# A change to a kernel

A Trainium2 kernel in raw Bass. Each change is traced through the code before it is run; then its result is given, and at the end why.

## The inputs

From the reference program:

~~~python
kernel_name = 'mk_audio_tower_d1_tok_audfeat1024_r4_504683'
~~~

The reference program's inputs, by name, type and shape:

~~~text
x: float32 [8, 750, 256]
L0_tok_ln_gamma: float32 [512]
L0_tok_ln_beta: float32 [512]
L0_tok_W: float32 [256, 512]
L0_tok_b: float32 [256]
L0_attn_W_in: float32 [768, 256]
L0_attn_W_out: float32 [256, 256]
L0_attn_conv_w: float32 [256, 1, 4]
L0_attn_conv_b: float32 [256]
L0_attn_A_log: float32 [32, 256]
L0_attn_D_param: float32 [256]
L0_ffn_Wg: float32 [256, 8]
L0_ffn_bg: float32 [8]
L0_ffn_W1: float32 [8, 256, 1024]
L0_ffn_b1: float32 [8, 1024]
L0_ffn_W2: float32 [8, 1024, 256]
L0_ffn_b2: float32 [8, 256]
~~~

## The kernel

This version passes the check below. Parts that the changes do not touch are left out, as marked.

~~~python
import numpy as np
import concourse.bass as bass
from concourse import mybir
from contextlib import ExitStack
F32 = mybir.dt.float32
F16 = mybir.dt.float16
BF16 = mybir.dt.bfloat16
ALU = mybir.AluOpType
ACT = mybir.ActivationFunctionType
AX = mybir.AxisListType
RADD = bass.bass_isa.ReduceOp.add
NB = 8
D = 256
RF = 2
T = 375
NT, P = 3, 125
DH = D // 128
FK = D * RF // 128
# ... lines 19 to 26 stand in the diff
HJ = H // 128
STEPS = E * HJ
KC = 4
EPS = 1e-5
XS = 2.0 ** 11
WCAP = 2.0 ** 14
ZR = 2
# ... lines 34 to 43 stand in the diff
    return AT_SCAN + (n * SCAN_STEPS) // NS
def at_pair(p):
    return AT_SCAN + (p * SCAN_STEPS) // NP
# ... lines 47 to 55 left out
def build(nc, x, tok_w, tok_b, chan, win, wout, bg, w1, w2, b2, out):
    with ExitStack() as ctx:
        def sb(name, shape, dt=F32):
            return ctx.enter_context(nc.sbuf_tensor(name, shape, dt))
        def sem(name):
            return ctx.enter_context(nc.semaphore(name))
# ... lines 62 to 68 stand in the diff
        chan_s = sb("chan_s", [128, chan.shape[1]])
        view, at = {}, 0
        for name, dims in CHAN.items():
            width = int(np.prod(dims))
            view[name] = chan_s[:, at:at + width]
            if len(dims) > 1:
                view[name] = view[name].rearrange("p (a b) -> p a b", a=dims[0])
# ... lines 76 to 82 stand in the diff
        ssr = sb("ssr", [128, 3, E])
        s_w = sb("s_w", [128, 2, E])
        i_w = sb("i_w", [128, 2, E])
        fb = sb("fb", [128, E])
        ih = sb("ih", [128, E])
        sh = sb("sh", [128, E])
        zs = sb("zs", [128, E])
        hb_s = sb("hb_s", [128, E, HJ])
        dsc = sb("dsc", [128, E])
# ... lines 92 to 113 stand in the diff
        mv = sb("mv", [P, NT, 2])
        ve = sb("ve", [P, NT])
        rs = sb("rs", [P, NT])
        gz = sb("gz", [P, NT, E])
# ... lines 118 to 146 stand in the diff
            base_ready gsc_ready x2hi_ready x2lo_ready gcur_ready act_step dve_step hpad_zeroed
            z_ready relu_done lo_done mm2_done evac_done acc_step acc_done acc_init out_done
            sq_done scale_done ws_ready wlo_done wscale_step hscale_ready ab_done dve_passed pool_passed""".split()
# ... lines 150 to 163 stand in the diff
                  (b2_s, b2)]
        wbc_v = win[:, 2 * D:2 * D + 2 * NS].rearrange("(k p) (g n) -> p k g n", p=128, g=2)
# ... lines 166 to 192 stand in the diff
            sp.wait_ge(S["out_done"], 16 * (NB + 1))
        @block.tensor
        def _(pe):
            mm = nc.tensor.matmul
            def transposes(dst, src, k, width):
                for j in range(NT):
                    last = nc.tensor.transpose(dst[0:width, j * P:(j + 1) * P],
                                               src[:, j, k * 128:k * 128 + width], ident[0:P, 0:P])
                return last
            def token_major(name, src, parts, w, bank):
                for j in range(NT):
                    b, cols = rows(j)
                    for k in range(parts):
                        last = mm(M[0:P, bank + b, cols], src[:, k, j * P:(j + 1) * P], w[:, k, :],
# ... lines 207 to 233 stand in the diff
                    for g in range(2):
                        for k in range(DH):
                            last = mm(M[0:96, g, 0:T], wbc_s[:, k, g, :, :].rearrange("p r n -> p (r n)"), xT1[:, k, :], start=(k == 0), stop=(k == DH - 1))
                    last.then_inc(S["bc_psum"], 1)
# ... lines 238 to 248 stand in the diff
                if s == AT_GATE:
                    pe.wait_ge(S["xT2_ready"], b + 1)
                    for j in range(NT):
                        for k in range(DH):
                            last = mm(M[0:P, 0, j * E:(j + 1) * E], xT2[:, k, j * P:(j + 1) * P], wg_s[:, k, :],
                                      start=(k == 0), stop=(k == DH - 1))
                    last.then_inc(S["gate_psum"], 1)
                if s == AT_WT:
                    pe.wait_ge(S["gw_ready"], b + 1)
                    transposes(M[:, 1, :], gw, 0, E).then_inc(S["gwt_psum"], 1)
# ... lines 259 to 280 left out
            def first(f, s):
                e, j = s // HJ, s % HJ
                pe.wait_ge(S["relu_done"], STEPS * f + s + 1)
                n = 0
                for k in range(DH):
                    for wp, xp in ((0, 0), (0, 1), (1, 0)):
                        n += 1
                        last = mm(Z[:, s % ZR, 0:T], w1p[wp][:, e, k, j * 128:(j + 1) * 128], x2[xp][:, k, :],
                                  start=(n == 1), stop=(n == 3 * DH))
                last.then_inc(S["z_ready"], 1)
# ... lines 291 to 297 stand in the diff
                    for n, (hq, wp) in enumerate(((0, 0), (0, 1), (1, 0))):
                        last = mm(O[:, b, cols], hp[hq][:, s % HR, t * P:t * P + 128], w2p[wp][:, e, j, :],
                                  start=(j == 0 and n == 0 and t != 1), stop=(j == HJ - 1 and n == 2),
                                  skip_group_check=True)
                last.then_inc(S["mm2_done"], 1)
            def experts(f, s):
                first(f, s)
                if s < LAG:
                    return
                if s % HJ == LAG and s > HJ:
                    return
                if s % HJ == LAG + 1 and s > HJ:
                    second(f, s - LAG - 1)
                second(f, s - LAG)
            def tail(f):
# ... lines 313 to 326 stand in the diff
            tail(NB - 1)
        @block.scalar
# ... lines 329 to 368 stand in the diff
                if s == AT_GATE + 1:
                    act.wait_ge(S["gz_ready"], b + 1)
                    fn(gz[:, :, :], gz[:, :, :], ACT.Exp, scale=-1.0).then_inc(S["ge_ready"], 1)
            def next_rows(b):
                wait(act, "z_ready", STEPS * b)
# ... lines 374 to 380 stand in the diff
                e, j = s // HJ, s % HJ
                act.wait_ge(S["z_ready"], STEPS * f + s + 1)
                act.wait_ge(S["lo_done"], STEPS * f + s + 1)
                args = dict(bias=hb_s[:, e, j:j + 1], scale=zs[:, e:e + 1])
                fn(h32[:, s % HR, :], Z[:, s % ZR, 0:T], ACT.Relu, **args)
                act.wait_ge(S["mm2_done"], STEPS * f + s + 1)
# ... lines 387 to 398 stand in the diff
                    evacuate(f, s // HJ - 1)
            def split_weights(t):
                e, kind = t // 2, t % 2
                r = raw[t % SR]
                hi = (w1p if kind == 0 else w2p)[0][:, e, :, :].rearrange("p a b -> p (a b)")
                act.wait_ge(raw_in[t % SR], 16 * (t // SR + 1))
                fn(hi, r, ACT.Square, accum_out=ssq[:, kind, e:e + 1]).then_inc(S["sq_done"], 1)
                if t > 0:
                    scale_weights(t - 1)
            def scale_weights(t):
                e, kind = t // 2, t % 2
                r = raw[t % SR]
                hi = (w1p if kind == 0 else w2p)[0][:, e, :, :].rearrange("p a b -> p (a b)")
                act.wait_ge(S["scale_done"], t + 1)
                fn(hi, r, ACT.Copy, scale=s_w[:, kind, e:e + 1])
                fn(r, r, ACT.Copy, scale=s_w[:, kind, e:e + 1]).then_inc(S["ws_ready"], 1)
            nc.scalar.preload_act_table_set("natural_log_exp_and_others")
            act.sem_inc(S["relu_done"], ZR)
            act.sem_inc(S["evac_done"], 1)
            act.wait_ge(S["const_in"], N_CONST)
# ... lines 419 to 426 stand in the diff
            act.wait_ge(S["wlo_done"], 2 * E)
            next_rows(0)
# ... lines 429 to 442 stand in the diff
        @block.vector
# ... lines 444 to 450 stand in the diff
                    ins.then_inc(S["dve_step"], 1)
                    count[0] += 1
# ... lines 453 to 459 stand in the diff
                    dve.sem_inc(S["dve_passed"], 1)
                    for j in range(NT):
# ... lines 462 to 492 stand in the diff
                    for h in range(DH):
                        if k == 0:
                            n = step(v.tensor_scalar(u[:, h, :], up0[:, h, 0:T], cw_s[:, h, 0:1], cb_s[:, h:h + 1],
# ... lines 496 to 523 left out
                def scan(n):
                    dve.wait_ge(S["row_used"], ROWS * b + ROW_AT[0, n] + 1)
                    dve.wait_ge(S["decay_ready"], NS * b + n + 1)
                    flat = hs[:, n % SL, :, :].rearrange("p h t -> p (h t)")
                    v.tensor_tensor_scan(flat, decay[:, n % DR, :, :].rearrange("p h t -> p (h t)"), flat,
                                         0.0, ALU.mult, ALU.add).then_inc(S["scan_done"], 1)
                def weigh(n):
                    k = ROW_AT[1, n]
                    dve.wait_ge(S["row_ready"], ROWS * b + k + 1)
                    dve.wait_ge(S["scan_done"], NS * b + n + 1)
                    v.tensor_tensor(hs[:, n % SL, :, :], hs[:, n % SL, :, :],
                                    M[:, k % RR, 0:T].unsqueeze(1).broadcast_to([128, DH, T]),
# ... lines 536 to 554 stand in the diff
                dve.wait_ge(S["y_added"], (NP - 1) * (b + 1))
                for h in range(DH):
# ... lines 557 to 568 stand in the diff
                                       in1=bg_s[:, :].unsqueeze(1).broadcast_to([P, NT, E]),
                                       op0=ALU.mult, op1=ALU.add).then_inc(S["gz_ready"], 1)
# ... lines 571 to 573 left out
                v.scalar_tensor_tensor(out=gw[:, :, :], in0=gz[:, :, :], scalar=0.5, in1=gz[:, :, :],
                                       op0=ALU.is_gt, op1=ALU.mult).then_inc(S["gw_ready"], 1)
# ... lines 576 to 584 left out
                for j0, w in ((0, 2), (2, 1)):
                    src = M[0:P, 2 + j0 // 2, 0:w * D].rearrange("p (j c) -> p j c", j=w)
                    last = v.tensor_tensor(h0[:, j0:j0 + w, :], src, h0[:, j0:j0 + w, :], ALU.add)
                last.then_inc(S["base_ready"], 1)
                dve.wait_ge(S["x2hi_ready"], b + 1)
                v.tensor_tensor(x2[1], xT2[:, :, :], x2[0], ALU.subtract).then_inc(S["x2lo_ready"], 1)
                per_batch["steps"] = count[0]
            dve.wait_ge(S["ident_ready"], 1)
            for r in range(3):
# ... lines 594 to 602 stand in the diff
            nstep = [0]
            def step(ins):
# ... lines 605 to 637 stand in the diff
                    pool.wait_ge(S["out_done"], 16 * f + 16)
                    pool.wait_ge(S["base_ready"], f + 1)
                    pool.sem_inc(S["pool_passed"], 1)
                    g.tensor_copy(acc, h0[:, :, :]).then_inc(S["acc_init"], 1)
                if s % HJ == LAG + 1 and s > HJ:
                    gather(f, s // HJ - 1)
            def weight_scale(t):
                e, kind = t // 2, t % 2
                one = lambda z, k: z[:, k, e:e + 1]
                pool.wait_ge(S["sq_done"], t + 1)
                step(g.partition_all_reduce(one(ssr, kind), one(ssq, kind), 128, RADD))
                step(g.tensor_scalar(one(ssr, kind), one(ssr, kind), WCAP ** -2, 1e-30, ALU.mult, ALU.add))
                step(g.tensor_tensor(one(i_w, kind), one(ssr, kind), one(exps, 1), ALU.pow))
                g.tensor_tensor(one(s_w, kind), one(ssr, kind), one(exps, 0), ALU.pow).then_inc(S["scale_done"], 1)
            def weight_low(t):
                e, kind = t // 2, t % 2
                hi, lo = [w[:, e, :, :].rearrange("p a b -> p (a b)") for w in (w1p if kind == 0 else w2p)]
                pool.wait_ge(S["ws_ready"], t + 1)
                g.tensor_tensor(lo, raw[t % SR], hi, ALU.subtract).then_inc(S["wlo_done"], 1)
            def hidden_scales():
                step(g.partition_all_reduce(ssr[:, 2, :], ssq[:, 2, :], 128, RADD))
                step(g.tensor_scalar(ssr[:, 2, :], ssr[:, 2, :], WCAP ** -2, 1e-30, ALU.mult, ALU.add))
                step(g.tensor_tensor(fb[:, :], ssr[:, 2, :], exps[:, 1, :], ALU.pow))
                step(g.tensor_scalar(ih[:, :], i_w[:, 0, :], 16.0, 1.0, ALU.mult, ALU.mult))
                step(g.tensor_tensor(ih[:, :], ih[:, :], fb[:, :], ALU.add))
                step(g.tensor_tensor(sh[:, :], ih[:, :], exps[:, 2, :], ALU.pow))
                step(g.tensor_tensor(zs[:, :], sh[:, :], i_w[:, 0, :], ALU.mult))
                step(g.tensor_scalar(zs[:, :], zs[:, :], 1.0 / XS, 1.0, ALU.mult, ALU.mult))
                step(g.tensor_tensor(hb_s[:, :, :], b1_s[:, :, :], sh[:, :].unsqueeze(2).broadcast_to([128, E, HJ]),
# ... lines 667 to 673 stand in the diff
            for n, value in enumerate((-0.5, 0.5, -1.0)):
                g.memset(exps[:, n, :], value).then_inc(S["ident_set"], 1)
            pool.wait_ge(S["ident_zero"], 1)
            pool.wait_ge(S["ident_set"], 3)
            g.affine_select(out=ident[:, :], in_=ident[:, :], compare_op=ALU.not_equal, fill=1.0, base=0,
# ... lines 679 to 686 stand in the diff
                        weight_low(s // 4 - 1)
            weight_low(2 * E - 1)
            pool.wait_ge(S["ab_done"], 1)
            hidden_scales()
            pool.wait_ge(S["wlo_done"], 2 * E)
# ... lines 692 to 702 stand in the diff
def kernel(**inputs):
# ... lines 704 to 734 left out
~~~

## The check

Each version is built for the chip and then run in the instruction-level simulator with its race detector on. The run must end, and the outputs must be finite and agree with the reference within bounds. A version can fail by a data race, a semaphore race, a deadlock, NaN or inf, wrong values, a read of memory that it has not written, or a refusal by the build. The simulator fills memory that was never written with NaN and refuses most reads of bytes that still belong to an earlier tile.

## Change 1, to the kernel above

~~~diff
--- before.py
+++ after.py
@@ -19,8 +19,8 @@
 NS = 32
 NP = NS // 2
 ROWS = 2 * NS
-RR = 4
-DR = 4
+RR = 3
+DR = 3
 SL = 3
 E = 8
 H = 1024
@@ -34,10 +34,10 @@
 HR = 4
 LAG = 2
 HW = 384
-SR = 3
-AT_T0, AT_TOK, AT_T1, AT_U, AT_DELTA, AT_BC = 3, 5, 9, 10, 11, 12
-AT_OUT, AT_T2, AT_GATE, AT_WT, AT_B2 = 58, 60, 61, 62, 63
-AT_SCAN, SCAN_STEPS = 13, 44
+SR = 2
+AT_BC = 1
+AT_SCAN, SCAN_STEPS = 4, 46
+AT_OUT, AT_T2, AT_GATE, AT_WT, AT_B2 = 52, 56, 58, 60, 62
 def at_row(k):
     return AT_SCAN + (k * SCAN_STEPS) // ROWS
 def at_state(n):
@@ -62,7 +62,6 @@
         ident = sb("ident", [128, 128])
         pick = sb("pick", [96, NS], BF16)
         tokw_s = sb("tokw_s", [128, FK, D])
-        tokb_s = sb("tokb_s", [P, D])
         win_s = sb("win_s", [128, DH, 2 * D])
         wbc_s = sb("wbc_s", [128, DH, 2, 3, NS])
         wout_s = sb("wout_s", [128, DH, D])
@@ -76,7 +75,10 @@
             at += width
         gam_s, bet_s, cw_s, cb_s, a_s, d_s, wg_s, b1_s = view.values()
         bg_s = sb("bg_s", [P, E])
-        b2_s = sb("b2_s", [E, D])
+        row_s = sb("row_s", [33, D])
+        b2_s = row_s[0:E, :]
+        tokb_s = row_s[32:33, :]
+        one = ident[32:33, 32:33]
         w1p = [sb(f"w1_{p}", [128, E, DH, H], F16) for p in ("hi", "lo")]
         w2p = [sb(f"w2_{p}", [128, E, HJ, D], F16) for p in ("hi", "lo")]
         ssq = sb("ssq", [128, 3, E])
@@ -92,22 +94,27 @@
         exps = sb("exps", [128, 3, E])
         nhalf = sb("nhalf", [P, NT])
         decay = sb("decay", [128, DR, DH, T])
-        x_tok = decay[:, :, :, :].rearrange("p a h t -> p (a h t)")[0:P, 0:NT * D * RF].rearrange(
-            "p (j c) -> p j c", j=NT)
-        mix = sb("mix", [128, 8 * T])
-        xT0 = mix[:, 0:FK * T].rearrange("p (k t) -> p k t", k=FK)
-        xh = mix[0:P, 0:NT * D].rearrange("p (j c) -> p j c", j=NT)
-        xT1 = mix[:, 4 * T:6 * T].rearrange("p (k t) -> p k t", k=DH)
-        bct = mix[0:96, 0:2 * T].rearrange("p (k t) -> p k t", k=2)
-        bcm = mix[0:96, 2 * T:3 * T].bitcast(BF16).rearrange("p (k t) -> p k t", k=2)
-        hs = mix[:, 0:SL * DH * T].rearrange("p (n h t) -> p n h t", n=SL, h=DH)
-        y = mix[:, 6 * T:8 * T].rearrange("p (h t) -> p h t", h=DH)
+        hs = sb("hs", [128, SL, DH, T])
+        y = sb("y", [128, DH, T])
         up0 = sb("up0", [128, DH, T + KC - 1])
+        part = up0[:, :, KC - 1:]
         u = sb("u", [128, DH, T])
         dl = sb("dl", [128, DH, T])
-        xT2 = sb("xT2", [128, DH, T])
-        part = [up0[:, :, 0:T], xT2[:, :, :]]
         h0 = sb("h0", [P, NT, D])
+        bct = hs[0:96, 0, :, :]
+        bcm = hs[0:96, 1, 0, :].bitcast(BF16).rearrange("p (k t) -> p k t", k=2)
+        xh = hs[0:P, 0:2, :, :].rearrange("p s h t -> p (s h t)")[:, 0:NT * D].rearrange("p (j c) -> p j c", j=NT)
+        xT2 = hs[:, 2, :, :]
+        x_tok = sb("x_tok", [P, D * RF])
+        xT0_f = sb("xT0", [128, FK * P])
+        xT0 = xT0_f[:, :].rearrange("p (k t) -> p k t", k=FK)
+        xh1 = xT0_f[0:P, 0:D]
+        h0n = sb("h0n", [P, NT, D])
+        xT1 = sb("xT1", [128, DH, T])
+        stn = sb("stn", [P, 2, 6])
+        mvn = sb("mvn", [P, 2, 2])
+        ven = sb("ven", [P, 2])
+        rsn = sb("rsn", [P, 2])
         bcf = sb("bcf", [96, T])
         bcs = bcf[:, :].bitcast(BF16).rearrange("p (g t) -> p g t", g=2)
         st = sb("st", [P, NT, 6])
@@ -118,29 +125,32 @@
         gw = sb("gw", [P, NT, E])
         gwt = bcf[0:E, :]
         gsc = sb("gsc", [P, NT, E])
-        fa = sb("fa", [128, SR * 2048])
+        FA = HR * T + NT * D + 2 * D + 2 * T + HR * HW
+        fa = sb("fa", [128, FA])
         raw = [fa[:, 2048 * n:2048 * (n + 1)] for n in range(SR)]
         h32 = fa[:, 0:HR * T].rearrange("p (r t) -> p r t", r=HR)
         o = HR * T
         acc = fa[0:P, o:o + NT * D].rearrange("p (j c) -> p j c", j=NT)
         o += NT * D
-        tmp = fa[0:P, o:o + NT * D].rearrange("p (j c) -> p j c", j=NT)
-        o += NT * D
+        tmp = fa[0:P, o:o + 2 * D].rearrange("p (j c) -> p j c", j=2)
+        o += 2 * D
         x2 = [fa[:, o + n * T:o + (n + 1) * T].bitcast(F16).rearrange("p (h t) -> p h t", h=DH)
               for n in range(2)]
         o += 2 * T
         hp = [fa[:, o + n * HR * HW // 2:o + (n + 1) * HR * HW // 2].bitcast(F16).rearrange(
             "p (r t) -> p r t", r=HR) for n in range(2)]
         o += HR * HW
-        assert o <= SR * 2048
+        assert o == FA and FA >= SR * 2048
         gcur = sb("gcur", [P, NT, E])
         M = ctx.enter_context(nc.psum_tensor("M", [128, 4, 512], F32))
         Z = ctx.enter_context(nc.psum_tensor("Z", [128, ZR, 512], F32))
+        X = M[:, RR, :]
         O = ctx.enter_context(nc.psum_tensor("O", [128, 2, 512], F32))
         def rows(tile):
             return tile // 2, slice((tile % 2) * D, (tile % 2) * D + D)
         names = """const_in tokw_in ident_zero ident_set ident_ready a_exp a_ready_neg b1sq_ready pool_step
-            x_in var_ready rstd_ready xhat0_ready xhat1_ready xhat2_ready xT0_psum xT0_act xT0_dve a_cleared
+            x_in var_ready rstd_ready xhat0_ready xhat1_ready xhat2_ready xT0_psum xT0_ready a_cleared
+            ahead_step xvar_ready xrstd_ready hvar_ready hrstd_ready h0n_ready beta_psum tokb_ready tokw_ready
             tok_psum h0_ready xT1_psum xT1_ready u_psum u_padded pad_zeroed delta_psum sp_ready delta_ready bc_psum
             bchi_ready bcs_ready decay_ready row_ready row_used scan_done part_ready y_added y_ready
             out_psum xT2_psum xT2_ready gate_psum gz_ready ge_ready gw_ready gwt_psum gwt_ready b2_psum
@@ -150,14 +160,14 @@
         S = {n: sem(n) for n in names}
         raw_in = [sem(f"raw_in{n}") for n in range(SR)]
         block = ctx.enter_context(nc.Block())
-        x_v = x.rearrange("b (j p r) c -> b p j (r c)", j=NT, p=P, r=RF)
+        x_v = x.rearrange("b (j p r) c -> b j p (r c)", j=NT, p=P, r=RF)
         out_v = out.rearrange("b (j p) c -> b p j c", j=NT, p=P)
         def wait(eng, name, value):
             if not isinstance(value, int) or value > 0:
                 eng.wait_ge(S[name], value)
         consts = [(chan_s, chan),
                   (tokw_s, tok_w.rearrange("(k p) n -> p k n", p=128)),
-                  (tokb_s, tok_b.partition_broadcast(P)),
+                  (tokb_s, tok_b.unsqueeze(0)),
                   (win_s, win[:, 0:2 * D].rearrange("(k p) n -> p k n", p=128)),
                   (wout_s, wout.rearrange("(k p) n -> p k n", p=128)),
                   (bg_s, bg.partition_broadcast(P)),
@@ -166,27 +176,38 @@
         N_CONST = 16 * (len(consts) + 6)
         @block.sync
         def _(sp):
-            sp.dma_start(x_tok, x_v[0]).then_inc(S["x_in"], 16)
+            def load_x(b, j):
+                wait(sp, "xT0_psum", NT * b + j)
+                sp.dma_start(x_tok[:, :], x_v[b, j]).then_inc(S["x_in"], 16)
+            def load_weights(t):
+                wait(sp, "wlo_done", t - SR + 1)
+                src = (w1[t // 2].rearrange("(k p) n -> p k n", p=128) if t % 2 == 0
+                       else w2[t // 2].rearrange("(j p) n -> p j n", p=128))
+                dst = raw[t % SR].rearrange("p (k n) -> p k n", k=DH if t % 2 == 0 else HJ)
+                sp.dma_start(dst, src).then_inc(raw_in[t % SR], 16)
+            def store(b):
+                sp.wait_ge(S["acc_done"], NT * E * (b + 1) + 2)
+                sp.dma_start(out_v[b], acc).then_inc(S["out_done"], 16)
+            load_x(0, 0)
             for n, (dst, src) in enumerate(consts):
                 sp.dma_start(dst[tuple(slice(None) for _ in dst.shape)], src).then_inc(S["const_in"], 16)
             for r in range(3):
                 for g in range(2):
                     sp.dma_start(wbc_s[:, :, g, r, :], wbc_v[:, :, g, :]).then_inc(S["const_in"], 16)
-            for t in range(2 * E):
-                wait(sp, "wlo_done", t - SR + 1)
-                src = (w1[t // 2].rearrange("(k p) n -> p k n", p=128) if t % 2 == 0
-                       else w2[t // 2].rearrange("(j p) n -> p j n", p=128))
-                dst = raw[t % SR].rearrange("p (k n) -> p k n", k=DH if t % 2 == 0 else HJ)
-                sp.dma_start(dst, src).then_inc(raw_in[t % SR], 16)
-            def load_x(b):
-                wait(sp, "scan_done", NS * b)
-                sp.dma_start(x_tok, x_v[b]).then_inc(S["x_in"], 16)
-            def store(b):
-                sp.wait_ge(S["acc_done"], E * b + E + 1)
-                sp.dma_start(out_v[b], acc).then_inc(S["out_done"], 16)
-            load_x(1)
+            for t in range(SR):
+                load_weights(t)
+            load_x(0, 1)
+            load_x(0, 2)
+            load_x(1, 0)
+            for t in range(SR, 2 * E):
+                load_weights(t)
+                if t == 3:
+                    load_x(1, 1)
+                if t == 7:
+                    load_x(1, 2)
             with sp.Fori(1, NB - 1) as i:
-                load_x(i + 1)
+                for j in range(NT):
+                    load_x(i + 1, j)
                 store(i - 1)
             store(NB - 2)
             store(NB - 1)
@@ -207,27 +228,38 @@
                                   start=(k == 0), stop=(k == parts - 1))
                     if j > 0:
                         last.then_inc(S[name], 1)
-            def mixer(b, s):
-                if s == AT_T0:
-                    if isinstance(b, int) and b == 0:
-                        pe.wait_ge(S["ident_ready"], 1)
-                        pe.wait_ge(S["const_in"], N_CONST)
-                    pe.wait_ge(S["xhat0_ready"], b + 1)
-                    for k in range(FK):
-                        transposes(M[:, k, :], x_tok, k, 128).then_inc(S["xT0_psum"], 1)
-                if s == AT_TOK:
-                    pe.wait_ge(S["xT0_act"], 2 * b + 2)
-                    pe.wait_ge(S["xT0_dve"], 2 * b + 2)
-                    token_major("tok_psum", xT0, FK, tokw_s, 0)
-                if s == AT_T1:
-                    pe.wait_ge(S["xhat1_ready"], b + 1)
-                    for h in range(DH):
-                        last = transposes(M[:, 2 + h, :], xh, h, 128)
-                    last.then_inc(S["xT1_psum"], 1)
-                if s == AT_U:
-                    pe.wait_ge(S["xT1_ready"], b + 1)
+            def turn_x(b, j):
+                pe.wait_ge(S["xhat0_ready"], NT * b + j + 1)
+                wait(pe, "xT1_ready", NT * b + j)
+                for k in range(FK):
+                    last = nc.tensor.transpose(X[:, k * P:(k + 1) * P], x_tok[:, k * 128:(k + 1) * 128],
+                                               ident[0:P, 0:P])
+                last.then_inc(S["xT0_psum"], 1)
+            def tokens(b, j):
+                pe.wait_ge(S["xT0_ready"], NT * b + j + 1)
+                mm(X[0:P, 0:D], one.broadcast_to([1, P]), tokb_s[:, :], start=True, stop=False)
+                for k in range(FK):
+                    last = mm(X[0:P, 0:D], xT0[:, k, :], tokw_s[:, k, :], start=False, stop=(k == FK - 1))
+                last.then_inc(S["tok_psum"], 1)
+            def turn_tokens(b, j):
+                pe.wait_ge(S["xhat1_ready"], NT * b + j + 1)
+                for h in range(DH):
+                    last = nc.tensor.transpose(X[:, D + h * P:D + (h + 1) * P], xh1[:, h * 128:(h + 1) * 128],
+                                               ident[0:P, 0:P])
+                last.then_inc(S["xT1_psum"], 1)
+            def ahead(b, s):
+                for j in range(NT):
+                    if s == at_pair(5 * j + 1) + 1:
+                        turn_x(b + 1, j)
+                    if s == at_pair(5 * j + 1) + 3:
+                        tokens(b + 1, j)
+                    if s == at_pair(5 * j + 4) + 1:
+                        turn_tokens(b + 1, j)
+            def mixer(b, s, more):
+                if s == 0:
+                    pe.wait_ge(S["xT1_ready"], NT * b + NT)
+                    wait(pe, "base_ready", b)
                     project("u_psum", 0, 0)
-                if s == AT_DELTA:
                     project("delta_psum", D, 2)
                 if s == AT_BC:
                     pe.wait_ge(S["u_padded"], b + 1)
@@ -238,11 +270,15 @@
                 for k in range(ROWS):
                     if s == at_row(k):
                         spread(b, k)
+                if more:
+                    ahead(b, s)
                 if s == AT_OUT:
                     pe.wait_ge(S["y_ready"], b + 1)
                     token_major("out_psum", y, DH, wout_s, 0)
                 if s == AT_T2:
                     pe.wait_ge(S["xhat2_ready"], b + 1)
+                    if more:
+                        pe.wait_ge(S["xT1_ready"], NT * b + 2 * NT)
                     for h in range(DH):
                         last = transposes(M[:, 2 + h, :], xh, h, 128)
                     last.then_inc(S["xT2_psum"], 1)
@@ -291,7 +327,7 @@
             def second(f, s):
                 e, j = s // HJ, s % HJ
                 if j == 0:
-                    pe.wait_ge(S["evac_done"], E * f + e + 1)
+                    pe.wait_ge(S["evac_done"], NT * (E * f + e) + 1)
                 pe.wait_ge(S["lo_done"], STEPS * f + s + 1 + HR)
                 for t in range(NT):
                     b, cols = rows(t)
@@ -313,14 +349,32 @@
                 for s in range(STEPS - LAG, STEPS):
                     second(f, s)
             pe.sem_inc(S["mm2_done"], HR)
+            pe.wait_ge(S["ident_ready"], 1)
+            pe.wait_ge(S["const_in"], N_CONST)
+            for k in range(FK):
+                mm(M[0:1, 0, 0:D], bet_s[:, k:k + 1], tokw_s[:, k, :], start=(k == 0), stop=False)
+            mm(M[0:1, 0, 0:D], one, tokb_s, start=False, stop=True).then_inc(S["beta_psum"], 1)
+            turn_x(0, 0)
+            pe.wait_ge(S["tokb_ready"], 1)
+            pe.wait_ge(S["tokw_ready"], 1)
+            for j in range(NT):
+                if j > 0:
+                    turn_x(0, j)
+                tokens(0, j)
+                turn_tokens(0, j)
             for s in range(STEPS):
-                mixer(0, s)
-            with pe.Fori(1, NB) as i:
-                pe.wait_ge(S["x2lo_ready"], i)
-                for s in range(STEPS):
-                    mixer(i, s)
-                    experts(i - 1, s)
-                tail(i - 1)
+                mixer(0, s, True)
+            def both(b, more):
+                mixer(b, 0, more)
+                pe.wait_ge(S["x2lo_ready"], b)
+                experts(b - 1, 0)
+                for s in range(1, STEPS):
+                    mixer(b, s, more)
+                    experts(b - 1, s)
+                tail(b - 1)
+            with pe.Fori(1, NB - 1) as i:
+                both(i, True)
+            both(NB - 1, False)
             pe.wait_ge(S["x2lo_ready"], NB)
             for s in range(STEPS):
                 experts(NB - 1, s)
@@ -329,40 +383,58 @@
         def _(act):
             fn = nc.scalar.activation
             ACT_STEPS = 2
-            def mixer(b, s):
-                if s == AT_T0 + 1:
-                    for k in range(FK // 2):
-                        act.wait_ge(S["xT0_psum"], FK * b + k + 1)
-                        fn(xT0[:, k, :], M[:, k, 0:T], ACT.Identity, bias=bet_s[:, k:k + 1],
-                           scale=gam_s[:, k:k + 1]).then_inc(S["xT0_act"], 1)
-                if s == AT_T1 + 1:
-                    act.wait_ge(S["xT1_psum"], b + 1)
-                    fn(xT1, M[:, 2:4, 0:T], ACT.Copy).then_inc(S["xT1_ready"], 1)
-                if s == AT_U + 1:
+            AT_H0 = AT_SCAN + 4
+            def input_turned(b, j):
+                act.wait_ge(S["xT0_psum"], NT * b + j + 1)
+                fn(xT0_f[:, :], X[:, 0:FK * P], ACT.Copy).then_inc(S["xT0_ready"], 1)
+            def token_rows(b, j):
+                act.wait_ge(S["tok_psum"], NT * b + j + 1)
+                wait(act, "h0_ready", b)
+                fn(h0n[:, j, :], X[0:P, 0:D], ACT.Relu).then_inc(S["h0n_ready"], 1)
+            def tokens_turned(b, j):
+                act.wait_ge(S["xT1_psum"], NT * b + j + 1)
+                wait(act, "bc_psum", b)
+                fn(xT1[:, :, j * P:(j + 1) * P], X[:, D:D + DH * P].rearrange("p (h t) -> p h t", h=DH),
+                   ACT.Copy).then_inc(S["xT1_ready"], 1)
+            def ahead(b, s):
+                for j in range(NT):
+                    if s == at_pair(5 * j + 1) + 2:
+                        input_turned(b + 1, j)
+                    if s == at_pair(5 * j + 1) + 4:
+                        token_rows(b + 1, j)
+                    if s == at_pair(5 * j + 4) + 2:
+                        tokens_turned(b + 1, j)
+            def mixer(b, s, more):
+                if s == 0:
                     act.wait_ge(S["u_psum"], b + 1)
                     fn(up0[:, :, KC - 1:], M[:, 0:2, 0:T], ACT.Copy).then_inc(S["u_padded"], 1)
-                if s == AT_DELTA + 1:
                     act.wait_ge(S["delta_psum"], b + 1)
                     fn(dl[:, :, :], M[:, 2:4, 0:T], ACT.Abs).then_inc(S["act_step"], 1)
                     act.wait_ge(S["act_step"], ACT_STEPS * b + 1)
                     fn(dl[:, :, :], dl[:, :, :], ACT.Exp, scale=-1.0).then_inc(S["act_step"], 1)
                     act.wait_ge(S["act_step"], ACT_STEPS * b + 2)
                     fn(dl[:, :, :], dl[:, :, :], ACT.Ln, bias=1.0).then_inc(S["sp_ready"], 1)
-                if s == AT_BC + 1:
+                if s == AT_BC:
                     act.wait_ge(S["bc_psum"], b + 1)
                     fn(bcs[:, :, :], M[0:96, 0:2, 0:T], ACT.Copy).then_inc(S["bchi_ready"], 1)
                 for n in range(NS):
-                    if s == max(at_state(n) - 1, AT_BC + 1):
+                    if s == max(at_state(n) - 1, AT_BC):
                         if n == 0:
                             if isinstance(b, int) and b == 0:
                                 act.wait_ge(S["a_ready_neg"], 1)
                             act.wait_ge(S["delta_ready"], b + 1)
-                            act.wait_ge(S["a_cleared"], b + 1)
+                            act.wait_ge(S["a_cleared"], 1)
                         if n >= DR:
                             act.wait_ge(S["scan_done"], NS * b + n - DR + 1)
                         for h in range(DH):
                             last = fn(decay[:, n % DR, h, 1:T], dl[:, h, 1:T], ACT.Exp, scale=a_s[:, h, n:n + 1])
                         last.then_inc(S["decay_ready"], 1)
+                if s == AT_H0:
+                    act.wait_ge(S["h0n_ready"], NT * b + NT)
+                    wait(act, "acc_init", b)
+                    fn(h0[:, :, :], h0n[:, :, :], ACT.Copy).then_inc(S["h0_ready"], 1)
+                if more:
+                    ahead(b, s)
                 if s == AT_T2 + 1:
                     act.wait_ge(S["xT2_psum"], b + 1)
                     fn(xT2[:, :, :], M[:, 2:4, 0:T], ACT.Copy, scale=XS).then_inc(S["xT2_ready"], 1)
@@ -374,7 +446,7 @@
                 act.wait_ge(S["xT2_ready"], b + 1)
                 fn(x2[0], xT2[:, :, :], ACT.Copy).then_inc(S["x2hi_ready"], 1)
             def next_gates(b):
-                act.wait_ge(S["evac_done"], E * b + 1)
+                act.wait_ge(S["evac_done"], NT * E * b + 1)
                 act.wait_ge(S["gsc_ready"], b + 1)
                 fn(gcur[:, :, :], gsc[:, :, :], ACT.Copy).then_inc(S["gcur_ready"], 1)
             def relu(f, s):
@@ -387,12 +459,12 @@
                 fn(hp[0][:, s % HR, 0:T], Z[:, s % ZR, 0:T], ACT.Relu, **args).then_inc(S["relu_done"], 1)
             def evacuate(f, e):
                 act.wait_ge(S["mm2_done"], STEPS * f + HJ * (e + 1) + HR)
-                act.wait_ge(S["acc_done"], E * f + e + 1)
                 act.wait_ge(S["gcur_ready"], f + 1)
                 for t in range(NT):
                     b, cols = rows(t)
-                    last = fn(tmp[:, t, :], O[0:P, b, cols], ACT.Copy, scale=gcur[:, t, e:e + 1])
-                last.then_inc(S["evac_done"], 1)
+                    act.wait_ge(S["acc_done"], NT * (E * f + e) + t + 1)
+                    fn(tmp[:, (NT * e + t) % 2, :], O[0:P, b, cols], ACT.Copy,
+                       scale=gcur[:, t, e:e + 1]).then_inc(S["evac_done"], 1)
             def experts(f, s):
                 relu(f, s)
                 if s % HJ == LAG - 1 and s > HJ:
@@ -419,8 +491,12 @@
             fn(a_s[:, :, :], a_s[:, :, :], ACT.Exp).then_inc(S["a_exp"], 1)
             act.wait_ge(S["a_exp"], 1)
             fn(a_s[:, :, :], a_s[:, :, :], ACT.Copy, scale=-1.0).then_inc(S["a_ready_neg"], 1)
+            for j in range(NT):
+                input_turned(0, j)
+                token_rows(0, j)
+                tokens_turned(0, j)
             for s in range(STEPS):
-                mixer(0, s)
+                mixer(0, s, True)
                 if s % 4 == 2:
                     split_weights(s // 4)
             scale_weights(2 * E - 1)
@@ -429,14 +505,16 @@
             next_gates(0)
             act.wait_ge(S["hscale_ready"], 1)
             act.wait_ge(S["hpad_zeroed"], 1)
-            with act.Fori(1, NB) as i:
+            def both(b, more):
                 for s in range(STEPS):
-                    mixer(i, s)
-                    if s == STEPS - 1:
-                        next_rows(i)
-                    experts(i - 1, s)
-                evacuate(i - 1, E - 1)
-                next_gates(i)
+                    mixer(b, s, more)
+                    experts(b - 1, s)
+                next_rows(b)
+                evacuate(b - 1, E - 1)
+                next_gates(b)
+            with act.Fori(1, NB - 1) as i:
+                both(i, True)
+            both(NB - 1, False)
             for s in range(STEPS):
                 experts(NB - 1, s)
             evacuate(NB - 1, E - 1)
@@ -444,7 +522,29 @@
         def _(dve):
             v = nc.vector
             per_batch = {}
-            def batch(b):
+            NORM = ({"variance": "xvar_ready", "rstd": "xrstd_ready", "rows": "xhat0_ready"},
+                    {"variance": "hvar_ready", "rstd": "hrstd_ready", "rows": "xhat1_ready"})
+            def stats(b, j, which):
+                if which == 0:
+                    dve.wait_ge(S["x_in"], 16 * (NT * b + j + 1))
+                else:
+                    dve.wait_ge(S["h0n_ready"], NT * b + j + 1)
+                v.bn_stats(stn[:, which, :], x_tok[:, :] if which == 0 else h0n[:, j, :]).then_inc(S["ahead_step"], 1)
+            def moments(b, j, which):
+                wait(dve, NORM[which]["rows"], NT * b + j)
+                dve.wait_ge(S["ahead_step"], 4 * (NT * b + j) + 2 * which + 1)
+                dve.sem_inc(S["dve_passed"], 1)
+                v.bn_aggr(mvn[:, which, :], stn[:, which, :]).then_inc(S["ahead_step"], 1)
+            def variance(b, j, which):
+                dve.wait_ge(S["ahead_step"], 4 * (NT * b + j) + 2 * which + 2)
+                v.tensor_scalar(ven[:, which:which + 1], mvn[:, which, 1:2], EPS, None,
+                                ALU.add).then_inc(S[NORM[which]["variance"]], 1)
+            def normalise(b, j, which):
+                dve.wait_ge(S[NORM[which]["rstd"]], NT * b + j + 1)
+                src, dst = (x_tok[:, :], x_tok[:, :]) if which == 0 else (h0n[:, j, :], xh1)
+                v.tensor_scalar(dst, src, mvn[:, which, 0:1], rsn[:, which:which + 1],
+                                ALU.subtract, ALU.mult).then_inc(S[NORM[which]["rows"]], 1)
+            def batch(b, more):
                 count = [0]
                 base = 0 if isinstance(b, int) and b == 0 else b * per_batch["steps"]
                 def step(ins):
@@ -453,7 +553,7 @@
                     return count[0]
                 def done(n):
                     dve.wait_ge(S["dve_step"], base + n)
-                def norm(src, dst, nth, name):
+                def norm(src, dst, name):
                     for j in range(NT):
                         n = step(v.bn_stats(st[:, j, :], src[:, j, :]))
                     done(n)
@@ -462,31 +562,15 @@
                         n = step(v.bn_aggr(mv[:, j, :], st[:, j, :]))
                     done(n)
                     v.tensor_scalar(ve[:, :], mv[:, :, 1], EPS, None, ALU.add).then_inc(S["var_ready"], 1)
-                    dve.wait_ge(S["rstd_ready"], 3 * b + nth)
+                    dve.wait_ge(S["rstd_ready"], b + 1)
                     for j in range(NT):
                         last = v.tensor_scalar(dst[:, j, :], src[:, j, :], mv[:, j, 0:1], rs[:, j:j + 1],
                                                ALU.subtract, ALU.mult)
                     last.then_inc(S[name], 1)
-                dve.wait_ge(S["x_in"], 16 * b + 16)
-                norm(x_tok, x_tok, 1, "xhat0_ready")
-                for k in range(FK // 2, FK):
-                    dve.wait_ge(S["xT0_psum"], FK * b + k + 1)
-                    v.tensor_scalar(xT0[:, k, :], M[:, k, 0:T], gam_s[:, k:k + 1], bet_s[:, k:k + 1],
-                                    ALU.mult, ALU.add).then_inc(S["xT0_dve"], 1)
-                v.memset(decay[:, :, :, :].rearrange("p a h t -> p (a h) t")[:, :, 0:1], 0.0).then_inc(S["a_cleared"], 1)
-                v.memset(up0[:, :, 0:KC - 1], 0.0).then_inc(S["pad_zeroed"], 1)
-                wait(dve, "acc_init", b)
-                for j0, w in ((0, 2), (2, 1)):
-                    dve.wait_ge(S["tok_psum"], 2 * b + 1 + j0 // 2)
-                    src = M[0:P, j0 // 2, 0:w * D].rearrange("p (j c) -> p j c", j=w)
-                    n = step(v.tensor_tensor(h0[:, j0:j0 + w, :], src,
-                                             tokb_s[:, :].unsqueeze(1).broadcast_to([P, w, D]), ALU.add))
-                done(n)
-                n = step(v.tensor_scalar(h0[:, :, :], h0[:, :, :], 0.0, None, ALU.max))
-                done(n)
-                norm(h0, xh, 2, "xhat1_ready")
                 dve.wait_ge(S["u_padded"], b + 1)
-                dve.wait_ge(S["pad_zeroed"], b + 1)
+                if isinstance(b, int) and b == 0:
+                    dve.wait_ge(S["pad_zeroed"], 1)
+                wait(dve, "x2lo_ready", b)
                 for k in range(KC):
                     if k:
                         done(n)
@@ -536,19 +620,27 @@
                                     ALU.mult).then_inc(S["row_used"], 1)
                 def pair_sum(p):
                     dve.wait_ge(S["row_used"], ROWS * b + ROW_AT[1, 2 * p + 1] + 1)
-                    if p > 2:
-                        dve.wait_ge(S["y_added"], (NP - 1) * b + p - 2)
-                    v.tensor_tensor(y if p == 0 else part[p % 2], hs[:, 2 * p % SL, :, :],
+                    if p > 1:
+                        dve.wait_ge(S["y_added"], (NP - 1) * b + p - 1)
+                    v.tensor_tensor(y[:, :, :] if p == 0 else part, hs[:, 2 * p % SL, :, :],
                                     hs[:, (2 * p + 1) % SL, :, :], ALU.add).then_inc(S["part_ready"], 1)
                 drive(0)
                 scan(0)
                 for p in range(NP):
+                    if more and p % 5 in (1, 4) and p < 5 * NT:
+                        normalise(b + 1, p // 5, p % 5 // 4)
                     drive(2 * p + 1)
+                    if more and p % 5 in (0, 3) and p < 5 * NT:
+                        stats(b + 1, p // 5, p % 5 // 3)
                     weigh(2 * p)
                     scan(2 * p + 1)
+                    if more and p % 5 in (0, 3) and p < 5 * NT:
+                        moments(b + 1, p // 5, p % 5 // 3)
                     if p < NP - 1:
                         drive(2 * p + 2)
                     weigh(2 * p + 1)
+                    if more and p % 5 in (0, 3) and p < 5 * NT:
+                        variance(b + 1, p // 5, p % 5 // 3)
                     if p < NP - 1:
                         scan(2 * p + 2)
                     pair_sum(p)
@@ -557,12 +649,13 @@
                     last = v.scalar_tensor_tensor(out=y[:, h, :], in0=u[:, h, :], scalar=d_s[:, h:h + 1],
                                                   in1=y[:, h, :], op0=ALU.mult, op1=ALU.add)
                 last.then_inc(S["y_ready"], 1)
+                dve.wait_ge(S["h0_ready"], b + 1)
                 for j0, w in ((0, 2), (2, 1)):
                     dve.wait_ge(S["out_psum"], 2 * b + 1 + j0 // 2)
                     src = M[0:P, j0 // 2, 0:w * D].rearrange("p (j c) -> p j c", j=w)
                     n = step(v.tensor_tensor(h0[:, j0:j0 + w, :], src, h0[:, j0:j0 + w, :], ALU.add))
                 done(n)
-                norm(h0, xh, 3, "xhat2_ready")
+                norm(h0, xh, "xhat2_ready")
                 dve.wait_ge(S["gate_psum"], b + 1)
                 gp = M[0:P, 0, 0:NT * E].rearrange("p (j e) -> p j e", j=NT)
                 v.scalar_tensor_tensor(out=gz[:, :, :], in0=gp, scalar=1.0 / XS,
@@ -594,9 +687,27 @@
                 last = v.tensor_copy(pick[32 * r:32 * (r + 1), :], ident[32 * r:32 * (r + 1), 32 * r:32 * (r + 1)])
             dve.wait_ge(S["b1sq_ready"], 1)
             v.tensor_reduce(ssq[:, 2, :], hb_s[:, :, :], AX.X, ALU.add).then_inc(S["ab_done"], 1)
-            batch(0)
-            with dve.Fori(1, NB) as i:
-                batch(i)
+            v.memset(decay[:, :, :, :].rearrange("p a h t -> p (a h) t")[:, :, 0:1], 0.0).then_inc(S["a_cleared"], 1)
+            v.memset(up0[:, :, 0:KC - 1], 0.0).then_inc(S["pad_zeroed"], 1)
+            stats(0, 0, 0)
+            moments(0, 0, 0)
+            variance(0, 0, 0)
+            normalise(0, 0, 0)
+            dve.wait_ge(S["beta_psum"], 1)
+            v.tensor_copy(tokb_s, M[0:1, 0, 0:D]).then_inc(S["tokb_ready"], 1)
+            v.tensor_tensor(tokw_s[:, :, :], tokw_s[:, :, :], gam_s.unsqueeze(2).broadcast_to([128, FK, D]),
+                            ALU.mult).then_inc(S["tokw_ready"], 1)
+            for j in range(NT):
+                for which in range(2):
+                    if j + which > 0:
+                        stats(0, j, which)
+                        moments(0, j, which)
+                        variance(0, j, which)
+                        normalise(0, j, which)
+            batch(0, True)
+            with dve.Fori(1, NB - 1) as i:
+                batch(i, True)
+            batch(NB - 1, False)
         @block.gpsimd
         def _(pool):
             g = nc.gpsimd
@@ -605,33 +716,37 @@
                 nstep[0] += 1
                 ins.then_inc(S["pool_step"], 1)
                 pool.wait_ge(S["pool_step"], nstep[0])
-            def power(b, nth):
-                pool.wait_ge(S["var_ready"], 3 * b + nth)
+            def ahead_power(b, j, which):
+                pool.wait_ge(S["hvar_ready" if which else "xvar_ready"], NT * b + j + 1)
+                g.tensor_tensor(rsn[:, which:which + 1], ven[:, which:which + 1], nhalf[:, 0:1],
+                                ALU.pow).then_inc(S["hrstd_ready" if which else "xrstd_ready"], 1)
+            def power(b):
+                pool.wait_ge(S["var_ready"], b + 1)
                 g.tensor_tensor(rs[:, :], ve[:, :], nhalf[:, :], ALU.pow).then_inc(S["rstd_ready"], 1)
-            def mixer(b, s):
-                if s == 1:
-                    power(b, 1)
-                if s == AT_T1 - 1:
-                    power(b, 2)
-                for p in range(1, NP):
-                    if s == at_pair(p) + 3:
+            def mixer(b, s, more):
+                for p in range(NP):
+                    if more and s == at_pair(p) + 2 and p % 5 in (0, 3) and p < 5 * NT:
+                        ahead_power(b + 1, p // 5, p % 5 // 3)
+                    if s == at_pair(p) + 3 and p > 0:
                         pool.wait_ge(S["part_ready"], NP * b + p + 1)
                         if p > 1:
                             pool.wait_ge(S["y_added"], (NP - 1) * b + p - 1)
-                        g.tensor_tensor(y, y, part[p % 2], ALU.add).then_inc(S["y_added"], 1)
-                if s == AT_T2 - 1:
-                    power(b, 3)
+                        g.tensor_tensor(y[:, :, :], y[:, :, :], part, ALU.add).then_inc(S["y_added"], 1)
+                if s == AT_T2 - 2:
+                    power(b)
             def low(f, s):
                 pool.wait_ge(S["relu_done"], STEPS * f + s + 1 + ZR)
                 g.tensor_tensor(hp[1][:, s % HR, 0:T], h32[:, s % HR, :], hp[0][:, s % HR, 0:T],
                                 ALU.subtract).then_inc(S["lo_done"], 1)
             def gather(f, e):
-                pool.wait_ge(S["evac_done"], E * f + e + 2)
-                if e > 0:
-                    pool.wait_ge(S["acc_done"], E * f + e + 1)
-                else:
-                    pool.wait_ge(S["acc_init"], f + 1)
-                g.tensor_tensor(acc, acc, tmp, ALU.add).then_inc(S["acc_done"], 1)
+                for t in range(NT):
+                    pool.wait_ge(S["evac_done"], NT * (E * f + e) + t + 2)
+                    if e > 0:
+                        pool.wait_ge(S["acc_done"], NT * (E * f + e) + t)
+                    elif t == 0:
+                        pool.wait_ge(S["acc_init"], f + 1)
+                    g.tensor_tensor(acc[:, t, :], acc[:, t, :], tmp[:, (NT * e + t) % 2, :],
+                                    ALU.add).then_inc(S["acc_done"], 1)
             def experts(f, s):
                 low(f, s)
                 if s == 4:
@@ -667,7 +782,7 @@
                                      ALU.mult))
                 g.tensor_tensor(dsc[:, :], ih[:, :], i_w[:, 1, :], ALU.mult).then_inc(S["hscale_ready"], 1)
             pool.sem_inc(S["lo_done"], HR)
-            pool.sem_inc(S["acc_done"], 1)
+            pool.sem_inc(S["acc_done"], 2)
             pool.sem_inc(S["out_done"], 16)
             g.memset(ident[:, :], 0.0).then_inc(S["ident_zero"], 1)
             g.memset(nhalf[:, :], -0.5)
@@ -679,8 +794,11 @@
                             pattern=[[-1, 128]], channel_multiplier=1).then_inc(S["ident_ready"], 1)
             pool.wait_ge(S["const_in"], N_CONST)
             g.tensor_tensor(hb_s[:, :, :], b1_s[:, :, :], b1_s[:, :, :], ALU.mult).then_inc(S["b1sq_ready"], 1)
+            for j in range(NT):
+                for which in range(2):
+                    ahead_power(0, j, which)
             for s in range(STEPS):
-                mixer(0, s)
+                mixer(0, s, True)
                 if s % 4 == 2:
                     weight_scale(s // 4)
                     if s > 4:
@@ -692,11 +810,14 @@
             for n in range(2):
                 last = g.memset(hp[n][:, :, T:HW], 0.0)
             last.then_inc(S["hpad_zeroed"], 1)
-            with pool.Fori(1, NB) as i:
+            def both(b, more):
                 for s in range(STEPS):
-                    mixer(i, s)
-                    experts(i - 1, s)
-                gather(i - 1, E - 1)
+                    mixer(b, s, more)
+                    experts(b - 1, s)
+                gather(b - 1, E - 1)
+            with pool.Fori(1, NB - 1) as i:
+                both(i, True)
+            both(NB - 1, False)
             for s in range(STEPS):
                 experts(NB - 1, s)
             gather(NB - 1, E - 1)
~~~

### Trace

1. Hunks in order.
 - Constants: RR and DR go 4→3, SR 3→2; the step constants move (AT_SCAN=4, SCAN_STEPS=46, AT_OUT=52 and on).
 - SBUF: `tokb_s` becomes partition 32 of `row_s`, and `one` is `ident[32:33, 32:33]`. `mix` splits into `hs` and `y`. `xT2`, `bct`, `bcm`, `xh` are views of `hs`, and `part` is a view of `up0`. New are `x_tok`, `xT0`, `h0n`, `xT1`, `stn`, `mvn`, `ven`, `rsn`.
 - `fa` is resized to FA; `tmp` shrinks from three tiles to two. `X` is PSUM bank 3 of `M`.
 - Semaphores: new names; `xT0_psum`, `tok_psum`, `xT1_psum`, `xT1_ready`, `xhat0_ready`, `xhat1_ready` now count per tile.
 - Sync: input loads go per token tile, among the weight loads.
 - PE, ACT, DVE, Pool: a batch's input stage runs inside the previous batch's scan; the last batch is peeled.
 - ACT `evacuate` and Pool `gather` now signal per tile through `evac_done` and `acc_done`; the initial `acc_done` is 2.

2. Space. `decay` loses 3000 bytes, `xT2` 3000, `tokb_s` 1024, and `fa` goes from 24576 to 20264 (FA = 1500+768+512+750+1536 = 5066 words). Added are `x_tok` 2048, `xT0` 2000, `h0n` 3072, `xT1` 3000. The total falls, and FA ≥ 2·2048 holds.

3. Does bank 3 collide? `turn_x` writes X columns 0..499, ACT reads them after `xT0_psum`, `tokens` waits `xT0_ready`, ACT reads after `tok_psum`, `turn_tokens` writes columns 256..505 after `xhat1_ready`, and the next `turn_x` waits `xT1_ready`. Spread rows use `k % 3`, so banks 0..2. The delta projection uses banks 2 and 3 after `pe.wait_ge(S["xT1_ready"], NT * b + NT)`. Ordered.

4. Is `xT0_f` shared safely with `xh1`? DVE writes `xh1` only after `h0n_ready`, hence after `tok_psum`. ACT rewrites `xT0_f` after the next `xT0_psum`; that transpose follows `turn_tokens` on PE, whose matmuls complete in program order according to the Trainium skill's TensorE page. Ordered.

5. Start-up. PE computes the beta row from the unscaled `tokw_s`, then signals `beta_psum`; DVE waits on it before rewriting `tokb_s` and `tokw_s`, and PE waits `tokb_ready` and `tokw_ready` before `tokens(0, 0)`. `turn_x(0, 0)` needs `xhat0_ready` 1, which DVE gives before its beta wait. The K=1 operands, `one` and `tokb_s`, both start at partition 32. No cycle here.

6. Sync order. `load_x(0, 1)` waits `xT0_psum` 1, and `load_x(1, 0)` waits 3. Weight t=2 waits `wlo_done` 1 (Pool s=6) and is wanted by ACT at s=10. `load_x(1, 1)` after t=3 waits `xT0_psum` 4, from PE s = at_pair(1)+1 = 7, and is wanted at p=5. `load_x(1, 2)` waits 5, from PE s=22, and is wanted at p=10. Satisfiable.

7. Does Pool's new `ahead_power` block too early? At s = at_pair(p)+2 it waits for `variance`, which follows `weigh(2p+1)`. If rows go in consumption order (the ROW_AT lines are left out), that is row 4p+4, spread at PE s = at_pair(p+1) ≤ at_pair(p)+3. To get there PE's `second` needs lows through at_pair(p), while Pool has finished through at_pair(p)+1. It closes on the printed lines with one step of slack.

8. The new `evacuate`. For each t: `act.wait_ge(S["acc_done"], NT * (E * f + e) + t + 1)`. For f=0, e=0 the waits are 1, 2 and 3. `pool.sem_inc(S["acc_done"], 2)` supplies 2, so t=0 and t=1 pass into `tmp` slots 0 and 1. For t=2, slot 0 must be free, and acc_done 3 needs one increment from `gather`, namely `gather(0, 0)` with t=0. Before the change, the wait `E * f + e + 1` asked only for the previous expert's gather.

9. Where does each engine stand then? ACT's `experts` does `relu(f, s)`, then `if s % HJ == LAG - 1 and s > HJ:` runs `evacuate`. HJ is 8 and LAG is 2, so this happens at s=9, after relu 9. Its `mm2_done` wait, 8+4=12, is met: four preset, and `second` 0..7, the last issued at PE s=9. ACT cannot reach relu 10 until `evacuate(0, 0)` issues its third copy.

10. Does Pool reach `gather(0, 0)` before relu 10? Pool's `experts` does `low(f, s)` first and calls `gather` only at `s % HJ == LAG + 1 and s > HJ`, which is s=11. `low(0, 9)` waits `relu_done` 9+1+2=12, which two preset plus relus 0..9 meet. `low(0, 10)` waits 13, and the thirteenth increment is relu 10's. So Pool stops at s=10 with `acc_done` at 2.

11. Could another increment break it? `acc_done` is raised only by the preset 2 and by `gather`; `relu_done` only by the preset ZR=2 and by `relu`. Pool's queue is walked in program order, so `gather` cannot pass `low(0, 10)`; likewise ACT. ACT holds at t=2 for acc_done 3, and Pool holds at `low(0, 10)` for ACT's relu 10. The cycle has two members and does not depend on timing.

12. Is the point reached? It lies in iteration 1 of both loops, the first with expert work. `acc_init` at Pool s=4 needs `out_done` 16 (preset) and `base_ready` 1 (batch 0). `gcur_ready` comes from `next_gates(0)`, whose `evac_done` wait of 1 is preset. All are met.

13. Remaining aliases. `xT2` (slot 2 of `hs`) is read by the x2lo subtraction; DVE's own wait on `x2lo_ready` precedes the next batch's work. `part` over `up0` is reused by ACT only after PE's `base_ready` wait, which follows all `y_added`. `h0` is rewritten by ACT after `acc_init`. No earlier race is seen.

14. Weighing. Banks, aliases, loads and the start-up fold all close. The two-slot `tmp` does not: its third copy needs a gather that Pool issues two steps later, behind a relu that ACT has not run. This is certain on every schedule, in the second batch's pass at s=9 to 10. Forecast: the run hangs.

Verdict before the run: it deadlocks (chance of passing: 3 in 100).

### Result

The version deadlocked.

~~~text
DeadlockException: Deadlock detected!
simulate(): machine quiescent with 8 timeline(s) still parked — deadlock:
  Core 0: ACT waits for PL, PL waits for ACT.
  The program has branches, so an instruction said to be still to come may never run.
  Core 0: ACT is stuck at I-4842 (Activation, kernel.py:466): acc_done (Sem171) is 2 and must be >= 3. PL I-8499 (TensorTensor, kernel.py:748) would add 1, but comes 5 instructions after I-8486, where PL is stuck; 71 more instructions would add to it.
  Core 0: PL is stuck at I-8486 (TensorTensor, kernel.py:739): relu_done (Sem166) is 12 and must be >= 13. ACT I-4724 (Activation, kernel.py:459) adds 1 on each pass of its loop, and ACT is stuck in that loop at I-4842; 191 more instructions would add to it.
  Core 0: SP is stuck at I-9450 (FusedRegOps, just before kernel.py:181): xT0_psum (Sem115) is 7 and must be >= 8. PE I-611 (Matmult, kernel.py:235) adds 1 on each pass of its loop, and PE is stuck in that loop at I-721; 2 more instructions would add to it.
  Core 0: PE is stuck at I-721 (RegisterAlu, just before kernel.py:335): evac_done (Sem169) is 3 and must be >= 4. ACT I-4834 (Activation, kernel.py:466) adds 1 on each pass of its loop, and ACT is stuck in that loop at I-4842; 71 more instructions would add to it.
  Core 0: DVE is stuck at I-7107 (TensorScalarPtr, kernel.py:612): decay_ready (Sem140) is 37 and must be >= 38. ACT I-4744 (Activation, kernel.py:430) adds 1 on each 
~~~

## Trying a fix

Steps 8 to 11 found it: ACT's third copy lacks `acc_done` 3 (it is 2), and Pool's `low(0, 10)` lacks `relu_done` 13 (it is 12). The two-tile `tmp` needs `gather` before relu 10, so Pool must issue it at ACT's evacuation step.

~~~diff
--- before.py
+++ after.py
@@ -755,5 +755,5 @@
                     pool.sem_inc(S["pool_passed"], 1)
                     g.tensor_copy(acc, h0[:, :, :]).then_inc(S["acc_init"], 1)
-                if s % HJ == LAG + 1 and s > HJ:
+                if s % HJ == LAG - 1 and s > HJ:
                     gather(f, s // HJ - 1)
             def weight_scale(t):
~~~

After `low(0, 9)` Pool gathers tile 0, which frees the slot for ACT's third copy; relu 10 follows. The counts stay the same. Pool now holds its mixer steps 18, 34 and 50 behind an evacuation, but PE's and ACT's steps 17, 33 and 49 appear not to need them, if rows go in consumption order. A race or wrong value that the hang hid remains the main risk. Chance of passing: 77 in 100.

The patched version passed the check.

The run confirms that moving `gather` up ends the hang and that the patched version passes; it was not run on a chip. The patch cures the fault and keeps the two-tile `tmp`. Pool's mixer steps 27, 35 and 43, like the three named above, now also come after a gather that they used to precede. "Pool must issue it" there is too strong: a third tile in `tmp`, with matching counts and with room made for it in SBUF, is another place to mend. The forecast's row order guesses at left-out `ROW_AT` lines.

## Why change 1 failed

The deciding order is in the code: each engine runs its own stream in order, and each of the two waits sat ahead of the instruction that would satisfy the other. Before the change, `tmp` had three tiles and `evacuate` waited only for the previous expert's gather, so a gather issued two steps later was harmless. A chip would hang as well; the Trainium skill's page on debugging hangs lists unsatisfiable semaphore waits as a cause.

The trace in hindsight. Steps 8 to 11 decided it. The message settles step 12, since the machine did reach this point. PE's wait for `evac_done`, the first of expert 1, is a consequence. Step 7 rested on an assumed order of `ROW_AT`, which is left out, and step 3's bank claim rested partly on `spread`, also left out; the failing run stopped before testing them fully. The patched version ran on to the end and passed with those lines unchanged, so no second fault showed behind the hang, and the trace had named none.

To carry over. When a buffer handed between two in-order engines loses slots, count the credits free when a call begins against the copies made in it, then check whether the release that the producer still needs stands behind a wait that only the producer's later instructions can meet.
